# A change to a kernel

A Trainium2 kernel in raw Bass for eight cores. Each change is traced through the code before it is run; then its result is given, and at the end why.

## The inputs

From the reference program:

~~~python
kernel_name = 'mk_perceiver_d1_seqx_r4_2c4d3d'
~~~

The reference program's inputs, by name, type and shape, before any split over the cores:

~~~text
x: float32 [32, 64, 256]
ctx_1024: float32 [32, 1601, 256]
fside_1x16xSxS2_0: float32 [1, 16, 64, 1601]
L0_xattn_wq: float32 [256, 16, 16]
L0_xattn_bq: float32 [16, 16]
L0_xattn_wk: float32 [256, 16, 16]
L0_xattn_bk: float32 [16, 16]
L0_xattn_wv: float32 [256, 16, 16]
L0_xattn_bv: float32 [16, 16]
L0_xattn_wo: float32 [16, 16, 256]
L0_xattn_bo: float32 [256]
L0_attn_Wq: float32 [256, 2048]
L0_attn_Wk: float32 [256, 256]
L0_attn_Wv: float32 [256, 256]
L0_attn_Wg: float32 [256, 96]
L0_attn_Wo: float32 [2048, 256]
L0_ffn_W_router: float32 [256, 8]
L0_ffn_b_router: float32 [8]
L0_ffn_W1: float32 [8, 256, 1024]
L0_ffn_b1: float32 [8, 1024]
L0_ffn_W2: float32 [8, 1024, 256]
L0_ffn_b2: float32 [8, 256]
~~~

## The kernel

This version passes the check below. Parts that the changes do not touch are left out, as marked.

~~~python
from contextlib import ExitStack
import numpy as np
import concourse.bass as bass
from concourse import mybir
F32 = mybir.dt.float32
F32R = mybir.dt.float32r
ALU = mybir.AluOpType
ACT = mybir.ActivationFunctionType
AX = mybir.AxisListType
P = 128
NCORES = 8
B_ALL, LQ, D = 32, 64, 256
B = B_ALL // NCORES
S = 1601
TOK = B * LQ
NT = TOK // P
KC = D // P
EPS = 1e-5
LOWEST = -3.0e38
BANK = 512
H, HD = 16, 16
NPAIR = H // 2
PR = 2 * HD
NR, QR, QS_PARTS = 4, 32, 4
GROUPS = 2 * LQ // QR
ROUNDS = KC * GROUPS
NCHUNK, NROUND = B * KC, B * ROUNDS
SP = S + 1
COLS = [(0, 384), (384, 384), (768, 384), (1152, 450)]
THIRDS = [(0, 768), (768, 1152), (1152, SP)]
NTHIRD = len(THIRDS)
NCOL = len(COLS)
ST = -(-S // P)
LAST = S - (ST - 1) * P
TB = -(-ST // 2)
KEYS_KEPT, SLOTS, TOTALS = 3, 6, 2 * ROUNDS
SUM_TILES = (range(0, 7), range(7, ST))
PARTS = [(k, slice(*of)) for of in THIRDS for k in range(KC)]
FIRST_EVENTS = {0: [("k", 1, 0), ("k", 1, 1), ("v", 0)], 1: [("v", 1), ("v", 2), ("k", 1, 2)], 2: [("k", 1, 3), ("v", 3), ("v", 4)],
                3: [("v", 5), ("v", 6)]}
EVENTS = {4: [("k", 0, 0), ("k", 0, 1), ("v", 0)], 5: [("k", 0, 2)], 6: [("k", 0, 3), ("v", 1)], 7: [("v", 2), ("k", 1, 0)],
          8: [("k", 1, 1), ("k", 1, 2), ("k", 1, 3)], 9: [("v", 3)], 10: [("v", 4)], 11: [("v", 5), ("v", 6)]}
LAST_EVENTS = {4: [("k", 0, 0), ("k", 0, 1), ("v", 0)], 5: [("k", 0, 2), ("v", 1)], 6: [("k", 0, 3), ("v", 2)],
               7: [("k", 1, 0), ("k", 1, 1)], 8: [("k", 1, 2), ("v", 3)], 9: [("k", 1, 3), ("v", 4)], 10: [("v", 5), ("v", 6)]}
HIGH_AT = {3: 1, 4: 2}
FIRST_SPLITS = {2: ["high0"], 3: ["high1", "low0"], 4: ["low2", "low3"], 5: ["low4", "low5"]}
FIRST_LOW_ON_VECTOR = (3, 1)
SPLITS = {1: ["high0", "high1"], 2: ["low0"], 3: ["low1"], 4: ["low2", "low3"], 5: ["low4", "low5"]}
EVENTS_OF_BATCH = KC * NCOL + TB
IN_THREE = (B - 1) * EVENTS_OF_BATCH
BEFORE_SCORES = 2
NH, KV, DH = 32, 4, 64
GH = NH // KV
QC = NH * DH // P
CH = GH // 2
UNITS = NT * KV
RING = 4
HEADS_OUT_AT, NORM_SUMS_AT, NORM_AT = (0, 1), (1, 1), (2, 1)
ZERO_AT, ROOT_AT, TWICE_AT = (3, 1), (2, 0), (4, 1)
TURN_NORMED_AT, KEEP_NORMED_AT = (2, 1), (2, 1)
FILL_AT = {(3, 1): [(0, 0), (0, 1)], (4, 0): [(1, 0), (1, 1)], (4, 1): [(2, 0), (2, 1)], (5, 1): [(3, 0), (3, 1)], (6, 1): [(4, 0), (4, 1)],
           (7, 0): [(5, 0), (5, 1)], (ROUNDS, 2): [(6, 0)], (ROUNDS, 3): [(6, 1)]}
KEEP_AT = {(3, 1): [0], (4, 1): [1, 2], (6, 1): [3], (7, 0): [4], (ROUNDS, 1): [5], (ROUNDS, 3): [6]}
GATES_AT, MASK_AT = (ROUNDS, 1), (6, 1)
FIRST_SCORES_AT, FIRST_TOPS_AT, FIRST_EXPS_AT, FIRST_SCALE_AT = {(7, 1): 0, (ROUNDS, 0): 1}, {(7, 1): 0, (ROUNDS, 1): 1}, {(ROUNDS, 0): 0, (ROUNDS, 1): 1}, (ROUNDS, 3)
IN_HALVES = (UNITS - 2, UNITS - 1)
REST = []
FILL_AFTER = {1: [0, 1], 2: [2, 3, 4], 3: [5, 6]}
PROJECTED = max(FILL_AFTER) + 1
FIRST_SUMS_AT, FIRST_NORM_AT, TURN_FIRST_AT, KEEP_FIRST_AT = KV + 2, KV + 3, KV + 4, KV + 5
SUM_STEPS = 2
LN = 3
MASKED = -1.0e30
NE, FF = 8, 1024
FC = FF // P
UPB = FC // 2
RAW_H = 4
class Region:
    def __init__(self, at, end):
        self.at, self.end = at, end
class Phase:
    def __init__(self, sync, gpsimd, tensor, scalar, vector, done=None):
        self.sync, self.gpsimd, self.tensor, self.scalar, self.vector, self.done = sync, gpsimd, tensor, scalar, vector, done or {}
class Shared:
    pass
def in_order(b):
    events = LAST_EVENTS if b == B - 1 else EVENTS
    return [("k", 0, j) for j in range(NCOL)] * (b == 0) + sum((FIRST_EVENTS if b == 0 else events).values(), [])
def thirds_of(event):
    at, end = (COLS[event[2]][0], sum(COLS[event[2]])) if event[0] == "k" else (2 * event[1] * P, min((2 * event[1] + 2) * P, SP))
    return [i for i, (first, stop) in enumerate(THIRDS) if at < stop and first < end]
def rows_of(t):
    return P if t < ST - 1 else LAST
# ... lines 94 to 103 left out
        last = nc.vector.tensor_scalar(xn[:, j, :], x_all[:, j, :], mv[:, j, 0:1], std[:, j:j + 1],
                                       ALU.subtract, ALU.mult)
    return last
def layer_norm_root(pool, nc, std, minus_half, chain, std_ready):
    pool.wait_ge(chain, 2 * NT + 1)
    nc.gpsimd.tensor_tensor(std[:, :], std[:, :], minus_half[:, :], ALU.pow).then_inc(std_ready, 1)
def cross_attention(nc, dram, sb, bank, sem, keep):
    ident, heads, x_all, bo_x = keep.ident, keep.heads, keep.x_all, keep.bo_x
    early, scored, late = keep.early, keep.scored, keep.late
# ... lines 113 to 119 left out
    keep.when_projected = Region(keep.early_again.at, early.at)
    keep.when_split = Region(early.at - 2 * 4 * KC * D, early.at)
    KT = sb(early, "KT", [P, KEYS_KEPT, ST, QS_PARTS, QR])
    keep.when_keys_used, keep.always = Region(keep.when_projected.end, early.at), Region(early.at, early.end)
    bias = sb(scored, "bias", [P, ROUNDS, NR, ST * QR])
    V = [sb(late, f"V{r}", [P, ST, D]) for r in range(2)]
    probs = [sb(late, f"probs{r}", [P, NR, ST * QR]) for r in range(2)]
    PT = sb(late, "PT", [P, SLOTS // 2, 2, NR, ST * QR])
    QM = sb(late, "QM", [P, KC, B, 2, LQ])
# ... lines 129 to 142 left out
    score_bank, proj_bank, out_bank, small_bank = bank[0:4], [bank[4], bank[5], bank[7]], bank[6], bank[7]
# ... lines 144 to 152 left out
    p_filled, p_kept = sem("c_projected"), sem("c_projection_kept")
# ... lines 154 to 158 left out
    def before_projection(b, event):
        return b * EVENTS_OF_BATCH + in_order(b).index(event)
    def projected(b, event):
        return before_projection(b, event) + 1
    def bank_of(b, event):
        n = before_projection(b, event)
        return proj_bank[n % 3 if n < IN_THREE else (n - IN_THREE) % 2]
    def last_in_its_bank(n):
        return n - (3 if n < IN_THREE + 2 else 2)
    def last_of_third(b, i):
        return max(b * EVENTS_OF_BATCH + n + 1 for n, event in enumerate(in_order(b)) if i in thirds_of(event))
    def keys_of(n):
        return KT[:, (n + 1) % KEYS_KEPT, :, :, :]
    def tiles_of(f):
        return range(2 * f, min(2 * f + 2, ST))
    def slot_of(R):
        return R % SLOTS
    def turned_for(n, rows, r, t):
        first = GROUPS * n % SLOTS // 2
        pairs = PT[0:rows, first:first + 2] if first + 2 <= SLOTS // 2 else PT[0:rows, 0:SLOTS // 2:SLOTS // 2 - 1]
        return pairs[:, :, :, r, t * QR:(t + 1) * QR]
    def place_of_group(n, g):
        return g if GROUPS * n % SLOTS // 2 + 2 <= SLOTS // 2 else (g + 2) % GROUPS
    def events_at(R):
        b, s = divmod(R, ROUNDS)
        found = [(0, event) for event in FIRST_EVENTS.get(R, [])]
        for of, at in ((b + 1, s), (b, s + ROUNDS)):
            if 0 < of < B:
                found += [(of, event) for event in (LAST_EVENTS if of == B - 1 else EVENTS).get(at, [])]
        return found
    def sync(sp, meanwhile):
        chunked = lambda ap: ap.rearrange("(k p) n -> p k n", p=P)
        def load_context(b, third):
            if b:
                sp.wait_ge(p_filled, last_of_third(b - 1, third))
            for i, (k, cols) in list(enumerate(PARTS))[third * KC:(third + 1) * KC]:
                sp.dma_start(raw_c[:, k, cols], dram["ctxT"][b, k, :, cols]).then_inc(c_loaded[i], 16)
        def load_bias(n):
            sp.dma_start(bias[:, n, :, :], dram["bias"][n]).then_inc(bias_loaded[n], 16)
# ... lines 198 to 219 left out
        for b in range(2, B):
            for third in range(NTHIRD):
                load_context(b, third)
            meanwhile(sp, b)
    def gpsimd(pool, meanwhile):
        def context_low(b, i):
            k, cols = PARTS[i]
            pool.wait_ge(c_high[i // KC], KC * b + i % KC + 1)
            nc.gpsimd.tensor_tensor(cT[1][:, k, cols], raw_c[:, k, cols], cT[0][:, k, cols].bitcast(F32),
                                    ALU.subtract).then_inc(c_ready, 1)
        def context_high(b, i):
            k, cols = PARTS[i]
            pool.wait_ge(c_loaded[i], 16 * (b + 1))
            nc.gpsimd.tensor_copy(cT[0][:, k, cols], raw_c[:, k, cols]).then_inc(c_high[i // KC], 1)
        nc.gpsimd.memset(keep.minus_half[:, :], -0.5).then_inc(half_ready, 1)
        pool.wait_ge(half_ready, 1)
        nc.gpsimd.memset(KT[:, :, ST - 1, :, :], 0.0).then_inc(pads_zeroed, 1)
        layer_norm_root(pool, nc, std, keep.minus_half, chain, std_ready)
        pool.wait_ge(normed, 1)
# ... lines 239 to 241 left out
        def move_tops(R):
            pool.wait_ge(s_read, NR * (R + 1))
            if R >= 2:
                pool.wait_ge(neg_ready, R - 1)
            for a in range(QS_PARTS):
                if a:
                    pool.wait_ge(tops_moved, QS_PARTS * R + a)
                nc.gpsimd.tensor_copy(by_quarter[R % 2][:, a, :], top[R % 2][a * QR:(a + 1) * QR, :]).then_inc(tops_moved, 1)
        def spread_tops(R):
            pool.wait_ge(neg_ready, R + 1)
            pool.wait_ge(tops_moved, QS_PARTS * (R + 1))
            if R >= 2:
                pool.wait_ge(exp_done, NR * (R - 1))
            for a in range(QS_PARTS):
                if a:
                    pool.wait_ge(neg_spread, QS_PARTS * R + a)
                nc.gpsimd.tensor_copy(neg_max[R % 2][a * QR:(a + 1) * QR, :], neg_row[R % 2][:, :]).then_inc(neg_spread, 1)
        def split_context(b, what):
            i = int(what[-1])
            if what[:-1] == "high":
                context_high(b, i)
                pool.wait_ge(c_high[i // KC], KC * b + i % KC + 1)
            else:
                context_low(b, i)
                pool.wait_ge(c_ready, NTHIRD * KC * b + max(i, b == 1) + 1)
# ... lines 267 to 280 left out
        def three(to, left, right):
            todo = [(k, x, y) for k in range(KC) for x, y in ((0, 0), (0, 1), (1, 0))]
            for i, (k, x, y) in enumerate(todo):
                last = nc.tensor.matmul(to, left(k, x), right(k, y), start=(i == 0), stop=(i == len(todo) - 1))
            return last
# ... lines 286 to 352 left out
        def fold_heads(n):
            pe.wait_ge(out_read, n + 1)
            if n == 0:
                pe.wait_ge(late_loaded, 3 * 16)
            for g in range(GROUPS):
                nc.tensor.matmul(out_bank[g * QR:(g + 1) * QR, folded_at], raw_out[n % 2][:, place_of_group(n, g), :],
                                 fold[:, g // 2, :], start=True, stop=True)
            for g in range(GROUPS):
                last = nc.tensor.matmul(out_bank[g * QR:(g + 1) * QR, sums_at], same_query[:, :],
                                        total[:, (GROUPS * n + g) % TOTALS, :], start=True, stop=True)
            last.then_inc(folded, 1)
        def turn_heads(b):
            pe.wait_ge(scaled, KC * (b + 1))
            nc.tensor.transpose(out_bank[:, heads_at], by_query[:, :, :], ident[:, :]).then_inc(ct_turned, 1)
# ... lines 367 to 415 left out
    def scalar(act, meanwhile):
        def context_high(b, i):
            k, cols = PARTS[i]
            act.wait_ge(c_loaded[i], 16 * (b + 1))
            nc.scalar.copy(cT[0][:, k, cols], raw_c[:, k, cols]).then_inc(c_high[i // KC], 1)
        def keep_projected(b, event):
            act.wait_ge(p_filled, projected(b, event))
            if event[0] == "k":
                c, (at, n) = event[1], COLS[event[2]]
# ... lines 425 to 438 left out
        def keep_queries(c, h2):
            nc.scalar.activation(QM[:, c, :, h2, :], small_bank[:, c * TOK:(c + 1) * TOK].rearrange("p (b q) -> p b q", b=B), ACT.Identity,
                                 bias=bqm[:, c, h2:h2 + 1], scale=qmask[:, h2:h2 + 1]).then_inc(q_kept, 1)
        def wait_largest(R):
            act.wait_ge(neg_spread, QS_PARTS * (R + 1))
            if R >= TOTALS:
                act.wait_ge(folded, (R - TOTALS) // GROUPS + 1)
        def exponential(R, r):
            nc.scalar.activation(probs[R % 2][:, r, :], probs[R % 2][:, r, :], ACT.Exp, bias=neg_max[R % 2][:, r:r + 1],
                                 accum_out=total[:, R % TOTALS, r:r + 1]).then_inc(exp_done, 1)
        def keep_product(n):
            act.wait_ge(summed, n + 1)
            if n >= 2:
                act.wait_ge(folded, n - 1)
            nc.scalar.copy(raw_out[n % 2][:, :, :], out_bank[:, 0:P].rearrange("p (g q) -> p g q", g=GROUPS)).then_inc(out_read, 1)
        def step(R):
            n, g = divmod(R, GROUPS)
# ... lines 456 to 479 left out
        act.wait_ge(xT_filled, 1)
        nc.scalar.copy(xnT[:, :, :], out_bank[:, :].rearrange("p (k t) -> p k t", k=KC)).then_inc(xT_kept, 1)
        for i in range(NTHIRD * KC):
            context_high(0, i)
# ... lines 484 to 497 left out
    def vector(dve, meanwhile):
        def logits(R, r):
            if R < ROUNDS and r == 0:
                dve.wait_ge(bias_loaded[R], 16)
            if R >= 2 and r == 0:
                dve.wait_ge(turned, 2 * (R - 1))
            dve.wait_ge(s_filled, NR * R + r + 1)
            nc.vector.tensor_tensor_reduce(probs[R % 2][:, r, :], score_bank[r][:, 0:ST * QR], bias[:, R % ROUNDS, r, :], 1.0, LOWEST,
                                           ALU.add, ALU.max, top[R % 2][:, r:r + 1]).then_inc(s_read, 1)
        def largest(R):
            dve.wait_ge(tops_moved, QS_PARTS * (R + 1))
            if R >= 2:
                dve.wait_ge(neg_spread, QS_PARTS * (R - 1))
            nc.vector.tensor_reduce(neg_row[R % 2][:, :], by_quarter[R % 2][:, :, :].rearrange("q a r -> q r a"),
                                    AX.X, ALU.max, negate=True).then_inc(neg_ready, 1)
        def turn(R, half):
            parts = slice(half * NR // 2, (half + 1) * NR // 2)
            dve.wait_ge(exp_done, NR * R + parts.stop)
            if R >= SLOTS and half == 0:
                dve.wait_ge(summed, (R - SLOTS) // GROUPS + 1)
            nc.vector.transpose(PT[:, slot_of(R) // 2, slot_of(R) % 2, parts, :].rearrange("p r q -> p (r q)"),
                                probs[R % 2][:, parts, :].rearrange("p r q -> p (r q)")).then_inc(turned, 1)
        def scale_heads(n):
            b, c = divmod(n, KC)
            dve.wait_ge(folded, n + 1)
            nc.vector.reciprocal(inverse[:, :], out_bank[:, sums_at]).then_inc(inverted, 1)
            dve.wait_ge(inverted, n + 1)
            if c == 0 and b:
                dve.wait_ge(ct_turned, b)
            nc.vector.tensor_tensor(by_query[:, NR * c:NR * (c + 1), :], out_bank[:, folded_at].rearrange("p (r d) -> p r d", r=NR),
                                    inverse[:, :].rearrange("p (r x) -> p r x", x=1).to_broadcast([P, NR, HD]),
                                    ALU.mult).then_inc(scaled, 1)
        def keep_heads(b):
            dve.wait_ge(ct_turned, b + 1)
            nc.vector.tensor_tensor(heads[:, :, b * LQ:(b + 1) * LQ], out_bank[:, heads_at].rearrange("p (h q) -> p h q", h=2),
                                    bv[:, :].rearrange("p (h x) -> p h x", x=1).to_broadcast([P, 2, LQ]), ALU.add).then_inc(ct_ready, 1)
        def step(R):
            n, g = divmod(R, GROUPS)
# ... lines 536 to 550 left out
        def split_weights(w, raw, arrived, want, step_before):
            dve.wait_ge(arrived, want)
            nc.vector.tensor_copy(w[0][:, :, :], raw[:, :, :]).then_inc(w_step, 1)
            dve.wait_ge(w_step, step_before + 1)
            nc.vector.tensor_tensor(w[1][:, :, :], raw[:, :, :], w[0][:, :, :].bitcast(F32), ALU.subtract).then_inc(w_step, 1)
        dve.wait_ge(x_loaded, 16)
        layer_norm(dve, nc, x_all, stats, mv, std, xn, chain, std_ready).then_inc(normed, 1)
# ... lines 558 to 561 left out
        def context_low(b, i):
            k, cols = PARTS[i]
            dve.wait_ge(c_high[i // KC], KC * b + i % KC + 1)
            nc.vector.tensor_tensor(cT[1][:, k, cols], raw_c[:, k, cols], cT[0][:, k, cols].bitcast(F32),
                                    ALU.subtract).then_inc(c_ready, 1)
        for i in range(NTHIRD * KC):
            context_low(0, i)
# ... lines 569 to 572 left out
        meanwhile(dve, ROUNDS, 0)
        turn(NROUND - 1, 1)
        dve.wait_ge(late_loaded, 3 * 16)
        meanwhile(dve, ROUNDS, 1)
        scale_heads(NCHUNK - 1)
        meanwhile(dve, ROUNDS, 2)
        keep_heads(B - 1)
        meanwhile(dve, ROUNDS, 3)
    done = {"split": (w_step, 4), "first_heads": (ct_ready, B // 2), "first_kept": (p_kept, IN_THREE), "summed": (summed, NCHUNK), "heads": (ct_ready, B), "projected": (p_filled, EVENTS_OF_BATCH * B), "kept": (p_kept, EVENTS_OF_BATCH * B),
            "scored": (s_read, NR * NROUND), "keys": (s_filled, NR * GROUPS * (NCHUNK - 1))}
    return Phase(sync, gpsimd, tensor, scalar, vector, done)
def gated_attention(nc, dram, sb, bank, sem, keep, cross):
    x_all, CT, ident = keep.x_all, keep.heads, keep.ident
    projected, stacked, always, scored = keep.when_projected, keep.when_keys_used, keep.always, keep.scored_again
    where = [projected, scored]
    wo_x, wk = sb(always, "wo_x", [P, KC, D]), sb(keep.when_split, "a_wk", [P, KC, KV * 2 * DH])
    wv, wg = sb(projected, "a_wv", [P, KC, KV * DH]), sb(projected, "a_wg", [P, KC, NH * 3])
    wq, wo = sb(projected, "a_wq", [P, KC, NH * DH]), sb(scored, "a_wo", [P, QC, D])
    where_normed = [keep.late, scored]
    xn = [sb(where_normed[j], f"a_xn{j}", [P, D]) for j in range(NT)]
    xnT = [sb(where_normed[j], f"a_xnT{j}", [P, KC, P]) for j in range(NT)]
    xn_twice = [sb(where[j], f"xn_twice{j}", [P, KC, 2, 2, LQ]) for j in range(NT)]
    KB = [sb(where[j], f"a_KB{j}", [P, KV, 2, 2, LQ]) for j in range(NT)]
    VB = [sb(where[j], f"a_VB{j}", [P, 2, KV, 2, DH]) for j in range(NT)]
    raw_causal, causal = sb(stacked, "raw_causal", [P, GH * LQ]), sb(stacked, "causal", [P, GH * LQ], F32R)
    QT = [sb((stacked, scored)[j], f"a_QT{j}", [P, QC, P]) for j in range(NT)]
    A = [sb(scored, f"A{r}", [P, GH, LQ]) for r in range(RING)]
    AT = [sb(scored, f"AT{r}", [P, CH, 2, LQ]) for r in range(2)]
    OT = [sb(scored, f"OT{r}", [P, CH, 2, LQ]) for r in range(2)]
    ident_r, at_last = sb(always, "ident_r", [P, P], F32R), sb(always, "at_last", [P, 1])
    stats = [sb(always, f"a_stats{j}", [P, 6]) for j in range(NT)]
    mv, std = [sb(always, f"a_mv{j}", [P, 2]) for j in range(NT)], [sb(always, f"a_std{j}", [P, 1]) for j in range(NT)]
    neg_top = [sb(always, f"a_neg_top{r}", [P, GH]) for r in range(RING)]
    total = [sb(always, f"a_total{r}", [P, GH]) for r in range(RING)]
    gate = [sb(always, f"gate{j}", [P, NH * 3]) for j in range(NT)]
    gate_near, gate_mean = sb(always, "gate_near", [P, NT, NH]), sb(always, "gate_mean", [P, NT, NH])
    score_bank, turn_bank, fill_bank, out_bank, h_bank, wo_bank = bank[0:2], bank[2:4], bank[4:6], bank[6], bank[7], bank[7]
    FILLS = [("k", 0), ("q", 0), ("g", 0), ("q", 1), ("v", 0), ("q", 2), ("q", 3)]
    ON_ACT = {("k", 0), ("q", 0), ("g", 0), ("v", 0), ("q", 3)}
    wk_loaded, wg_loaded, wv_loaded = sem("a_wk_loaded"), sem("a_wg_loaded"), sem("a_wv_loaded")
    wq_loaded, late_loaded = [sem(f"a_wq_loaded{i}") for i in range(3)], sem("a_late_loaded")
    wo_x_loaded, wo_loaded, mask_ready, zeroed = sem("wo_x_loaded"), sem("wo_loaded"), sem("mask_ready"), sem("a_zeroed")
    h_filled, h_added = sem("h_filled"), sem("h_added")
    chain, std_ready, normed = sem("a_chain"), sem("a_std_ready"), sem("a_normed")
    xT_filled, xT_kept, twice_ready = sem("a_xT_filled"), sem("a_xT_kept"), sem("twice_ready")
    p_filled, kept_act, kept_dve = sem("p_filled"), sem("p_kept_act"), sem("p_kept_dve")
    gate_step, gate_ready = sem("gate_step"), sem("gate_ready")
    s_filled, top_ready, exp_done = sem("a_s_filled"), sem("a_top_ready"), sem("a_exp_done")
    sum_step, A_ready = sem("a_sum_step"), sem("A_ready")
    exp_half, A_half = sem("a_exp_half"), sem("A_half")
    t_filled, t_kept, o_filled, o_kept = sem("a_t_filled"), sem("a_t_kept"), sem("o_filled"), sem("o_kept")
    w_filled, w_added = sem("w_filled"), sem("w_added")
    def kept_before(j, n, on_act):
        return sum((x in ON_ACT) == on_act for x in FILLS * j + FILLS[:n])
    def wait_kept(eng, j, n):
        on_act = FILLS[n] in ON_ACT
        eng.wait_ge(kept_act if on_act else kept_dve, kept_before(j, n + 1, on_act))
    def fill_at(j, n):
        return fill_bank[(j * len(FILLS) + n) % 2]
    def meanwhile_sync(sp, b):
        chunked = lambda ap: ap.rearrange("(k p) n -> p k n", p=P)
        of_kv, of_next, rest = slice(0, GH * DH), slice(GH * DH, 2 * GH * DH), slice(2 * GH * DH, NH * DH)
        if b == 1:
            sp.dma_start(wo_x[:, :, :], chunked(dram["wo_x"])).then_inc(wo_x_loaded, 16)
            sp.dma_start(at_last[:, :], dram["at_last"]).then_inc(late_loaded, 16)
            sp.wait_ge(*cross["split"])
            sp.dma_start(wk[:, :, :], chunked(dram["a_wk"])).then_inc(wk_loaded, 16)
        if b == B - 1:
            sp.wait_ge(*cross["projected"])
            sp.dma_start(wq[:, :, of_kv], chunked(dram["a_wq"])[:, :, of_kv]).then_inc(wq_loaded[0], 16)
            sp.dma_start(wg[:, :, :], chunked(dram["a_wg"])).then_inc(wg_loaded, 16)
# ... lines 644 to 648 left out
            sp.wait_ge(*cross["summed"])
            sp.dma_start(wo[:, :, :], chunked(dram["a_wo"])).then_inc(wo_loaded, 16)
    def zero(pool, j):
        nc.gpsimd.memset(KB[j][:, :, :, :, :], 0.0).then_inc(zeroed, 1)
        nc.gpsimd.memset(VB[j][:, :, :, :, :], 0.0).then_inc(zeroed, 1)
    def twice(pool, j):
        pool.wait_ge(xT_kept, j + 1)
        for half in range(2):
            last = nc.gpsimd.tensor_copy(xn_twice[j][:, :, :, half, :], xnT[j][:, :, :].rearrange("p k (b s) -> p k b s", s=LQ))
        last.then_inc(twice_ready, 1)
    def meanwhile_gpsimd(pool, a, f):
        if (a, f) == ZERO_AT:
            pool.wait_ge(*cross["projected"])
            zero(pool, 0)
            pool.wait_ge(zeroed, 2)
        if (a, f) == ROOT_AT:
            norm_root(pool, 0)
            pool.wait_ge(std_ready, 1)
        if (a, f) == TWICE_AT:
            twice(pool, 0)
            pool.wait_ge(twice_ready, 1)
    def gpsimd(pool):
        pool.wait_ge(*cross["scored"])
        zero(pool, 1)
        norm_root(pool, 1)
        twice(pool, 1)
    def heads_out(pe, j):
        if j == 0:
            pe.wait_ge(*cross["first_heads"])
            pe.wait_ge(*cross["first_kept"])
        pe.wait_ge(wo_x_loaded, 16)
        to = h_bank
        for k in range(KC):
            last = nc.tensor.matmul(to[:, 0:D], CT[:, k, j * P:(j + 1) * P], wo_x[:, k, :], start=(k == 0), stop=(k == KC - 1))
        last.then_inc(h_filled, 1)
    def turn_normed(pe, j):
        pe.wait_ge(normed, j + 1)
        to = h_bank
        for k in range(KC):
            last = nc.tensor.transpose(to[:, D + k * P:D + (k + 1) * P], xn[j][:, k * P:(k + 1) * P], ident[:, :])
        last.then_inc(xT_filled, 1)
    def project(pe, j, n, part):
        kind, i = FILLS[n]
        to = fill_at(j, n)
        if part == 0:
# ... lines 694 to 707 left out
            elif j:
                wait_kept(pe, j - 1, n - 2 + len(FILLS))
        if kind == "q" or kind == "k":
            w = wq if kind == "q" else wk
# ... lines 712 to 722 left out
        if part == 1:
            last.then_inc(p_filled, 1)
    def scores(pe, m):
        j, kv = m // KV, m % KV
        if m == 0:
            pe.wait_ge(mask_ready, 2)
            pe.wait_ge(*cross["scored"])
        if m >= 2:
            pe.wait_ge(exp_done, m - 1)
        if kv == 0:
            wait_kept(pe, j, FILLS.index(("k", 0)))
        wait_kept(pe, j, FILLS.index(("q", kv)))
        to = score_bank[m % 2]
        nc.tensor.matmul(to[:, :], ident_r[:, :], causal[:, :], start=True, stop=False, skip_group_check=True)
# ... lines 737 to 742 left out
    def turn(pe, m):
        if m >= 2:
            pe.wait_ge(t_kept, m - 1)
        for c in range(CH):
            if m in IN_HALVES and c == 0:
                pe.wait_ge(A_half, IN_HALVES.index(m) + 1)
            elif c == (CH // 2 if m in IN_HALVES else 0):
                pe.wait_ge(A_ready, m + 1)
            last = nc.tensor.transpose(turn_bank[m % 2][:, c * P:(c + 1) * P], A[m % RING][:, 2 * c:2 * c + 2, :], ident[:, :])
        last.then_inc(t_filled, 1)
    def weigh(pe, m):
        j, kv = m // KV, m % KV
        if kv == 0:
            wait_kept(pe, j, FILLS.index(("v", 0)))
        pe.wait_ge(t_kept, m + 1)
        if m:
            pe.wait_ge(o_kept, m)
        for half in range(2):
            last = nc.tensor.matmul(out_bank[:, half * CH * LQ:(half + 1) * CH * LQ],
                                    VB[j][:, half, kv, :, :], AT[m % 2][:, :, half, :], start=True, stop=True)
        last.then_inc(o_filled, 1)
    def gated_out(pe, m):
        j, kv = m // KV, m % KV
        pe.wait_ge(o_kept, m + 1)
        if m == 0:
            pe.wait_ge(wo_loaded, 16)
        elif kv == 0:
            pe.wait_ge(w_added, j)
        for c in range(CH):
            last = nc.tensor.matmul(wo_bank[:, 0:D], OT[m % 2][:, c, :, :], wo[:, kv * CH + c, :],
                                    start=(kv == 0 and c == 0), stop=(kv == KV - 1 and c == CH - 1))
        last.then_inc(w_filled, 1)
    def meanwhile_tensor(pe, a, f):
        if (a, f) == HEADS_OUT_AT:
            heads_out(pe, 0)
        if (a, f) == TURN_NORMED_AT:
            turn_normed(pe, 0)
        for n, part in FILL_AT.get((a, f), []):
            project(pe, 0, n, part)
        if (a, f) in FIRST_SCORES_AT:
            scores(pe, FIRST_SCORES_AT[a, f])
    def tensor(pe, meanwhile):
        pe.wait_ge(*cross["heads"])
        heads_out(pe, 1)
        for i in REST:
            for part in range(2):
# ... lines 789 to 792 left out
        for n in range(1, UNITS + 2):
# ... lines 794 to 811 left out
            meanwhile(pe, n)
    def keep_projection(eng, j, n, copy):
        kind, i = FILLS[n]
        src = fill_at(j, n)
        eng.wait_ge(p_filled, j * len(FILLS) + n + 1)
        if kind == "q":
            if (j, i) == (0, 0):
# ... lines 819 to 828 left out
    def keep_on_vector(dve, j, n):
        keep_projection(dve, j, n, lambda o, s, by: nc.vector.tensor_scalar(o, s, by, None, ALU.mult)).then_inc(kept_dve, 1)
    def keep_on_scalar(act, j, n):
        if FILLS[n][0] == "g":
            act.wait_ge(p_filled, j * len(FILLS) + n + 1)
            nc.scalar.activation(gate[j][:, :], fill_at(j, n)[:, 0:NH * 3], ACT.Exp, scale=-1.0).then_inc(kept_act, 1)
        else:
            keep_projection(act, j, n, lambda o, s, by: nc.scalar.activation(o, s, ACT.Copy, scale=by)).then_inc(kept_act, 1)
    def norm_sums(dve, j):
        if j == 0:
            dve.wait_ge(keep.bo_added, 1)
        dve.wait_ge(h_filled, j + 1)
        nc.vector.tensor_tensor(x_all[:, j, :], h_bank[:, 0:D], x_all[:, j, :], ALU.add).then_inc(h_added, 1)
        dve.wait_ge(h_added, j + 1)
        nc.vector.bn_stats(stats[j][:, :], x_all[:, j, :]).then_inc(chain, 1)
        dve.wait_ge(chain, LN * j + 1)
        nc.vector.bn_aggr(mv[j][:, :], stats[j][:, :]).then_inc(chain, 1)
        dve.wait_ge(chain, LN * j + 2)
        nc.vector.tensor_scalar(std[j][:, :], mv[j][:, 1:2], EPS, None, ALU.add).then_inc(chain, 1)
    def norm_root(pool, j):
        pool.wait_ge(chain, LN * (j + 1))
        nc.gpsimd.tensor_tensor(std[j][:, :], std[j][:, :], keep.minus_half[:, 0:1], ALU.pow).then_inc(std_ready, 1)
    def norm(dve, j):
        dve.wait_ge(std_ready, j + 1)
        nc.vector.tensor_scalar(xn[j][:, :], x_all[:, j, :], mv[j][:, 0:1], std[j][:, :], ALU.subtract, ALU.mult).then_inc(normed, 1)
    def keep_normed(act, j):
        act.wait_ge(xT_filled, j + 1)
        nc.scalar.copy(xnT[j][:, :, :], h_bank[:, D:2 * D].rearrange("p (k t) -> p k t", k=KC)).then_inc(xT_kept, 1)
    def gates(dve, j):
        wait_kept(dve, j, FILLS.index(("g", 0)))
        nc.vector.tensor_scalar(gate[j][:, :], gate[j][:, :], 1.0, None, ALU.add).then_inc(gate_step, 1)
        dve.wait_ge(gate_step, 2 * j + 1)
        nc.vector.reciprocal(gate[j][:, :], gate[j][:, :]).then_inc(gate_step, 1)
        dve.wait_ge(gate_step, 2 * j + 2)
        dve.wait_ge(late_loaded, 2 * 16)
        by_kind = gate[j][:, :].rearrange("p (h k) -> p h k", k=3)
        nc.vector.tensor_tensor(gate_near[:, j, :], by_kind[:, :, 1], by_kind[:, :, 2], ALU.add).then_inc(gate_ready, 1)
        nc.vector.tensor_scalar(gate_mean[:, j, :], by_kind[:, :, 0], at_last[:, 0:1], None, ALU.mult).then_inc(gate_ready, 1)
    def tops(dve, m):
        r = m % RING
        dve.wait_ge(s_filled, m + 1)
        if m >= RING:
            dve.wait_ge(exp_done, m - RING + 1)
        nc.vector.tensor_reduce(neg_top[r][:, :], score_bank[m % 2][:, :].rearrange("p (h s) -> p h s", h=GH),
                                AX.X, ALU.max, negate=True).then_inc(top_ready, 1)
    def exponentials(act, m, part):
        r = m % RING
# ... lines 876 to 886 left out
    def scale(dve, m, part=None):
        r, j, kv = m % RING, m // KV, m % KV
        heads_from, n = ((part or 0) * CH, GH if part is None else CH)
        before = SUM_STEPS * (m + len([u for u in IN_HALVES if u < m]) + (part or 0))
        sums = total[r][:, heads_from:heads_from + n]
        if part == 0:
            dve.wait_ge(exp_half, IN_HALVES.index(m) + 1)
        else:
            dve.wait_ge(exp_done, m + 1)
        nc.vector.reciprocal(sums, sums).then_inc(sum_step, 1)
        dve.wait_ge(sum_step, before + 1)
        if kv == 0:
            dve.wait_ge(gate_ready, 2 * (j + 1))
        nc.vector.tensor_tensor(sums, sums, gate_near[:, j, kv * GH + heads_from:kv * GH + heads_from + n], ALU.mult).then_inc(sum_step, 1)
        dve.wait_ge(sum_step, before + SUM_STEPS)
        for h in range(heads_from, heads_from + n):
            last = nc.vector.tensor_scalar(A[r][:, h, :], A[r][:, h, :], total[r][:, h:h + 1],
                                           gate_mean[:, j, kv * GH + h:kv * GH + h + 1], ALU.mult, ALU.add)
        if heads_from + n == GH:
            last.then_inc(A_ready, 1)
        else:
            last.then_inc(A_half, 1)
    def keep_turned(act, m):
        act.wait_ge(t_filled, m + 1)
        if m >= 2:
            act.wait_ge(o_filled, m - 1)
        nc.scalar.copy(AT[m % 2][:, :, :, :], turn_bank[m % 2][:, :].rearrange("p (c b t) -> p c b t", c=CH, b=2)).then_inc(t_kept, 1)
    def keep_out(act, m):
        act.wait_ge(o_filled, m + 1)
        if m >= 2:
            act.wait_ge(w_filled, m - 1)
        nc.scalar.copy(OT[m % 2][:, :, :, :].rearrange("p c b t -> p b c t"),
                       out_bank[:, :].rearrange("p (b c t) -> p b c t", b=2, c=CH)).then_inc(o_kept, 1)
    def add_out(dve, j):
        dve.wait_ge(w_filled, KV * (j + 1))
        nc.vector.tensor_tensor(x_all[:, j, :], wo_bank[:, 0:D], x_all[:, j, :], ALU.add).then_inc(w_added, 1)
    def meanwhile_vector(dve, a, f):
        if (a, f) == NORM_SUMS_AT:
            norm_sums(dve, 0)
        if (a, f) == NORM_AT:
            norm(dve, 0)
        for n in KEEP_AT.get((a, f), []):
            if FILLS[n] not in ON_ACT:
                keep_on_vector(dve, 0, n)
        if (a, f) == GATES_AT:
            gates(dve, 0)
        if (a, f) == MASK_AT:
            dve.wait_ge(late_loaded, 2 * 16)
            nc.vector.tensor_copy(causal[:, :], raw_causal[:, :]).then_inc(mask_ready, 1)
# ... lines 936 to 940 left out
    def vector(dve, meanwhile):
# ... lines 942 to 948 left out
        for n in range(1, UNITS + 2):
            if n + 1 < UNITS:
                if n + 1 == KV:
                    gates(dve, 1)
                if n + 1 == IN_HALVES[0]:
                    scale(dve, n + 1, 0)
                    tops(dve, n + 2)
                    scale(dve, n + 1, 1)
                    scale(dve, n + 2, 0)
                elif n + 1 == IN_HALVES[1]:
                    scale(dve, n + 1, 1)
                else:
                    scale(dve, n + 1)
                    tops(dve, n + 2)
            for i in FILL_AFTER.get(n, []):
                if FILLS[i] not in ON_ACT:
                    keep_on_vector(dve, 1, i)
            if n == KV + 1:
                add_out(dve, 0)
            meanwhile(dve, n)
        add_out(dve, 1)
    def meanwhile_scalar(act, a, f):
        if (a, f) == KEEP_NORMED_AT:
            keep_normed(act, 0)
        for n in KEEP_AT.get((a, f), []):
            if FILLS[n] in ON_ACT:
                keep_on_scalar(act, 0, n)
        if (a, f) in FIRST_EXPS_AT:
            for part in range(2):
                exponentials(act, FIRST_EXPS_AT[a, f], part)
    def scalar(act, meanwhile):
        keep_turned(act, 0)
        keep_normed(act, 1)
# ... lines 982 to 1009 left out
def experts(nc, dram, out, sb, bank, sem, keep, cross, gated):
# ... lines 1011 to 1018 left out
    wr, br, which = sb(small, "wr", [P, KC, NE]), sb(small, "br", [P, NE]), sb(small, "which", [P, NE])
# ... lines 1020 to 1044 left out
    def b2_place(e, j):
        return NT * max(2 * e - 1, 0) + j
    def share_place(e, j):
        return NT * min(2 * e + 2, 2 * NE - 1) + j
    def down_to(e, j):
        return bank[6][:, 0:D] if e == NE - 1 and j else down_bank[e % 2][:, j * D:(j + 1) * D]
    def sync(sp):
        def load_weights(e, n):
            if e == 2:
                sp.wait_ge(*((down_filled, NT) if n else (up_filled, UPB)))
            elif e > 2:
                sp.wait_ge(w_low[n], e - 2)
            sp.dma_start(raws[n][e % 2][:, :, :], dram[names[n]][e].rearrange("(k p) f -> p k f", p=P)).then_inc(raw_loaded[n][e % 2], 16)
# ... lines 1058 to 1080 left out
    def weights_low(eng, engine, e, n):
        w = ws[n][e % 2]
        eng.wait_ge(w_high[n], e)
        engine.tensor_tensor(w[1][:, :, :], raws[n][e % 2][:, :, :], w[0][:, :, :].bitcast(F32), ALU.subtract).then_inc(w_low[n], 1)
    def norm_sums(dve, j):
        done, count = gated["added"]
        dve.wait_ge(done, count - (NT - 1 - j))
        nc.vector.bn_stats(stats[j][:, :], x_all[:, j, :]).then_inc(chain, 1)
        dve.wait_ge(chain, LN * j + 1)
        nc.vector.bn_aggr(mv[j][:, :], stats[j][:, :]).then_inc(chain, 1)
        dve.wait_ge(chain, LN * j + 2)
        nc.vector.tensor_scalar(std[j][:, :], mv[j][:, 1:2], EPS, None, ALU.add).then_inc(chain, 1)
    def norm_root(pool, j):
        pool.wait_ge(chain, LN * (j + 1))
        nc.gpsimd.tensor_tensor(std[j][:, :], std[j][:, :], keep.minus_half[:, 0:1], ALU.pow).then_inc(std_ready, 1)
    def norm(dve, j):
        dve.wait_ge(std_ready, j + 1)
        nc.vector.tensor_scalar(xn[:, j, :], x_all[:, j, :], mv[j][:, 0:1], std[j][:, :], ALU.subtract, ALU.mult).then_inc(normed, 1)
    turned = lambda j, k: turn_bank[(j + k) % 2][:, j * TOK:j * TOK + P]
    of_tile = lambda to, j, k: to[:, k, j * P:(j + 1) * P]
    def turn_normed(pe, j):
        pe.wait_ge(normed, j + 1)
        for k in range(KC):
            nc.tensor.transpose(turned(j, k), xn[:, j, k * P:(k + 1) * P], ident[:, :]).then_inc(xT_filled, 1)
    def keep_whole(act, j):
        for k in range(KC):
            act.wait_ge(xT_filled, KC * j + k + 1)
            nc.scalar.copy(of_tile(xnT, j, k), turned(j, k)).then_inc(xT_kept, 1)
    def keep_high(act, j):
        for k in range(KC):
            nc.scalar.copy(of_tile(allT[0], j, k), turned(j, k)).then_inc(xT_high, 1)
    def keep_low(dve, j):
        for k in range(KC):
            dve.wait_ge(xT_high, KC * j + k + 1)
            nc.vector.tensor_tensor(of_tile(allT[1], j, k), turned(j, k), of_tile(allT[0], j, k).bitcast(F32), ALU.subtract).then_inc(all_kept, 1)
    def meanwhile_tensor(pe, n):
        if n == TURN_FIRST_AT:
            turn_normed(pe, 0)
    def meanwhile_scalar(act, n):
        if n == KEEP_FIRST_AT:
            keep_whole(act, 0)
            keep_high(act, 0)
            weights_high(act, nc.scalar.copy, 1, 0)
    def meanwhile_vector(dve, n):
        if n == FIRST_SUMS_AT:
            norm_sums(dve, 0)
        if n == FIRST_NORM_AT:
            norm(dve, 0)
        if n == KEEP_FIRST_AT:
            keep_low(dve, 0)
    def gpsimd(pool):
        norm_root(pool, 0)
        norm_root(pool, 1)
    def route(pe, j):
        pe.wait_ge(loaded, 64)
        pe.wait_ge(xT_kept, KC * (j + 1))
        for k in range(KC):
            last = nc.tensor.matmul(route_bank[:, j * NE:(j + 1) * NE], xnT[:, k, j * P:(j + 1) * P], wr[:, k, :],
                                    start=(k == 0), stop=(k == KC - 1))
        last.then_inc(r_filled, 1)
    def tensor(pe):
        def up_whole(j, q):
            for half in range(2):
                f, at = 2 * q + half, half * TOK + j * P
                for k in range(KC):
                    last = nc.tensor.matmul(up_bank[q][:, at:at + P], raw_w1[0][:, k, f * P:(f + 1) * P], of_tile(xnT, j, k),
                                            start=(k == 0), stop=(k == KC - 1))
            return last
# ... lines 1149 to 1157 left out
        def three(to, left, right, n_k):
            todo = [(k, x, y) for k in range(n_k) for x, y in ((0, 0), (0, 1), (1, 0))]
            for i, (k, x, y) in enumerate(todo):
                last = nc.tensor.matmul(to, left(k, x), right(k, y), start=(i == 0), stop=(i == len(todo) - 1))
            return last
        def up(e):
            r = e % 2
            if e == 1:
                pe.wait_ge(all_kept, KC * NT)
            pe.wait_ge(w_low[0], e)
            for q in range(UPB):
                pe.wait_ge(up_read, UPB * (e - 1) + q + 1)
                for half in range(2):
                    f = 2 * q + half
                    last = three(up_bank[q][:, half * TOK:(half + 1) * TOK], lambda k, x: w1[r][x][:, k, f * P:(f + 1) * P],
                                 lambda k, y: allT[y][:, k, :], KC)
                last.then_inc(up_filled, 1)
        def down_whole():
            pe.wait_ge(raw_loaded[1][0], 16)
            pe.wait_ge(up_read, UPB)
            for j in range(NT):
                for f in range(FC):
                    last = nc.tensor.matmul(down_to(0, j), h_whole[:, f, j * P:(j + 1) * P], raw_w2[0][:, f, :],
                                            start=(f == 0), stop=(f == FC - 1))
                last.then_inc(down_filled, 1)
# ... lines 1183 to 1204 left out
    def weights_high(eng, copy, e, n):
        eng.wait_ge(raw_loaded[n][e % 2], 16 * (e // 2 + 1))
        if e > 2:
            eng.wait_ge(*((down_filled, NT * (e - 1)) if n else (up_filled, UPB * (e - 1))))
        copy(ws[n][e % 2][0][:, :, :], raws[n][e % 2][:, :, :]).then_inc(w_high[n], 1)
# ... lines 1210 to 1212 left out
        def relu_whole():
            for q in range(UPB):
                act.wait_ge(up_filled, q + 1)
                for half in range(2):
                    last = nc.scalar.activation(h_whole[:, 2 * q + half, :], up_bank[q][:, half * TOK:(half + 1) * TOK], ACT.Relu,
                                                bias=b1[:, 0, 2 * q + half:2 * q + half + 1])
                last.then_inc(up_read, 1)
# ... lines 1220 to 1252 left out
        at = 1 + 2 * NT
# ... lines 1254 to 1277 left out
        def h_low(e):
            r = e % 2
            for q in range(UPB):
                dve.wait_ge(up_read, UPB * e + q + 1)
                nc.vector.tensor_tensor(hT[r][1][:, 2 * q:2 * q + 2, :], h_raw[q][:, :, :],
                                        hT[r][0][:, 2 * q:2 * q + 2, :].bitcast(F32), ALU.subtract).then_inc(h_kept, 1)
        def to_x(n, j, source, e):
            if n >= NT:
                dve.wait_ge(added, n - NT + 1)
            nc.vector.scalar_tensor_tensor(x_all[:, j, :], source, share[:, e * NT + j:e * NT + j + 1], x_all[:, j, :],
                                           ALU.mult, ALU.add).then_inc(added, 1)
        def add_b2(e):
            for j in range(NT):
                to_x(b2_place(e, j), j, b2[:, e, :], e)
        def add_share(e):
            for j in range(NT):
                dve.wait_ge(down_filled, NT * e + (j + 1 if e == NE - 1 else NT))
                to_x(share_place(e, j), j, down_to(e, j), e)
# ... lines 1296 to 1313 left out
def build_program(nc, dram, out):
    with ExitStack() as ctx:
        SIZE = nc.sbuf_bytes_remaining() if callable(nc.sbuf_bytes_remaining) else nc.sbuf_bytes_remaining
        SIZE = SIZE // 128 * 128 - 256
        arena = ctx.enter_context(nc.sbuf_tensor("arena", [P, SIZE // 4], F32))
        base = nc.sbuf_base - SIZE
        def region(at, size):
            return Region(at, at + size)
        def sb(where, name, shape, dt=F32):
            size = -(-4 * int(np.prod(shape[1:])) // 32) * 32
            assert where.at + size <= where.end, (name, where.at + size - where.end)
            tensor = nc.alloc_sbuf_tensor_at(name, shape, dt, offset=where.at)
            where.at += size
            return tensor
        EARLY, SCORED, WEIGHTS = 62400, 53248, 65536
        kept = region(base, 7168)
        early = region(kept.end, EARLY)
        scored = region(early.end, SCORED)
        late = region(scored.end, base + SIZE - scored.end)
        at = lambda r, skip=0: region(r.at + skip, r.end - r.at - skip)
        keep = Shared()
        keep.early, keep.scored, keep.late = early, scored, late
        keep.early_again, keep.scored_again = at(early), at(scored)
        keep.early_last, keep.scored_last, keep.late_again, keep.small = at(early), at(scored), at(late), at(late, WEIGHTS)
        keep.ident, keep.heads = sb(kept, "ident", [P, P]), sb(kept, "heads", [P, KC, TOK])
        keep.minus_half = sb(kept, "minus_half", [P, NT])
        keep.x_all, keep.bo_x = sb(kept, "x_all", [P, NT, D]), sb(kept, "bo_x", [P, D])
        V1 = late.at + 4 * ST * D
        keep.starting = region(V1, 4 * ST * D)
        bank = [ctx.enter_context(nc.psum_tensor(f"bank{n}", [P, BANK], F32)) for n in range(8)]
        sem = lambda name: ctx.enter_context(nc.semaphore(name))
        keep.bo_added = sem("bo_added")
# ... lines 1346 to 1350 left out
        def _(sp):
            cross.sync(sp, meanwhile.sync)
            ffn.sync(sp)
        @block.gpsimd
        def _(pool):
            cross.gpsimd(pool, meanwhile.gpsimd)
            gated.gpsimd(pool)
            ffn.gpsimd(pool)
        @block.tensor
        def _(pe):
            cross.tensor(pe, meanwhile.tensor)
            gated.tensor(pe, between.tensor)
            ffn.tensor(pe)
        @block.scalar
        def _(act):
            cross.scalar(act, meanwhile.scalar)
            gated.scalar(act, between.scalar)
            ffn.scalar(act)
        @block.vector
        def _(dve):
            cross.vector(dve, meanwhile.vector)
            gated.vector(dve, between.vector)
            ffn.vector(dve)
SPLIT = ("x", "ctxT")
def laid_out(inputs):
# ... lines 1376 to 1381 left out
    r = {
# ... lines 1383 to 1410 left out
        "causal": np.tile(np.where(query[:, None] >= np.arange(LQ)[None, :], f(0), f(MASKED)), (1, GH)),
        "at_last": np.where(query == LQ - 1, f(1 / LQ), f(0))[:, None],
        "which": np.tile(np.arange(NE, dtype=f), (P, 1)),
    }
    return {k: c(v) for k, v in r.items()}
def kernel(**inputs):
# ... lines 1417 to 1422 left out
    dram = {name: nc.dram_tensor("in_" + name, of_core(name, 0).shape, mybir.dt.from_np(v.dtype), kind="ExternalInput").ap()
            for name, v in arrays.items()}
    out = nc.dram_tensor("out", (TOK, D), F32, kind="ExternalOutput").ap()
# ... lines 1426 to 1430 left out
~~~

## The check

Each version is built for the chip and then run in the instruction-level simulator with its race detector on. The run must end, and the outputs must be finite and agree with the reference within bounds. A version can fail by a data race, a semaphore race, a deadlock, NaN or inf, wrong values, a read of memory that it has not written, or a refusal by the build. The simulator fills memory that was never written with NaN and refuses most reads of bytes that still belong to an earlier tile. The race detector takes semaphore waits and drains, with what follows from them, as order. Queue order serves between TensorE's matmuls and transposes, except in the row-tile case below; on another engine it does not order a compute instruction's write after an earlier compute instruction's read, whatever the distance. It also counts as data races, when nothing orders them, two engines on one PSUM bank and 32-partition quadrant, reads included; two matmuls from different row tiles of one tiling mode into one bank and quadrant; and two Pool instructions in which different Q7 cores both read or both write the same 16 partitions, the cores being counted from each operand's start partition. A wait on an engine's compute instruction covers its earlier compute instructions. Most reads of SBUF or PSUM bytes last written under another tensor's name are refused, padding included.

## Change 1, to the kernel above

~~~diff
--- before.py
+++ after.py
@@ -55,6 +55,9 @@
 CH = GH // 2
 UNITS = NT * KV
 RING = 4
+WO_PIECE = 2
+WO_ORDER = [2, 3, 4, 5, 6, 7, 0, 1]
+FFN_SIZE = 75776
 HEADS_OUT_AT, NORM_SUMS_AT, NORM_AT = (0, 1), (1, 1), (2, 1)
 ZERO_AT, ROOT_AT, TWICE_AT = (3, 1), (2, 0), (4, 1)
 TURN_NORMED_AT, KEEP_NORMED_AT = (2, 1), (2, 1)
@@ -585,6 +588,7 @@
     x_all, CT, ident = keep.x_all, keep.heads, keep.ident
     projected, stacked, always, scored = keep.when_projected, keep.when_keys_used, keep.always, keep.scored_again
     where = [projected, scored]
+    scored_start = scored.at
     wo_x, wk = sb(always, "wo_x", [P, KC, D]), sb(keep.when_split, "a_wk", [P, KC, KV * 2 * DH])
     wv, wg = sb(projected, "a_wv", [P, KC, KV * DH]), sb(projected, "a_wg", [P, KC, NH * 3])
     wq, wo = sb(projected, "a_wq", [P, KC, NH * DH]), sb(scored, "a_wo", [P, QC, D])
@@ -598,7 +602,14 @@
     QT = [sb((stacked, scored)[j], f"a_QT{j}", [P, QC, P]) for j in range(NT)]
     A = [sb(scored, f"A{r}", [P, GH, LQ]) for r in range(RING)]
     AT = [sb(scored, f"AT{r}", [P, CH, 2, LQ]) for r in range(2)]
-    OT = [sb(scored, f"OT{r}", [P, CH, 2, LQ]) for r in range(2)]
+    OT = [sb(scored, f"OT{r}", [P, CH, 2, LQ], F32R) for r in range(2)]
+    late_end = Region(keep.late_again.at + FFN_SIZE, keep.late.end)
+    wo_high = [sb((stacked, late_end)[h >= 3], f"a_wo_high{h}", [P, WO_PIECE, D], F32R) for h in range(QC // WO_PIECE)]
+    wo_low = sb(Region(scored_start, scored_start + 4 * QC * D), "a_wo_low", [P, QC, D], F32R)
+    low_start = keep.when_split.end - 4 * KC * KV * 2 * DH
+    keys_read = Region(low_start, keep.when_split.end)
+    OT_low = [sb(keys_read, f"OT_low{r}", [P, CH, 2, LQ], F32R) for r in range(2)]
+    OT_whole = sb(Region(low_start, low_start + 4 * CH * 2 * LQ), "OT_whole", [P, CH, 2, LQ])
     ident_r, at_last = sb(always, "ident_r", [P, P], F32R), sb(always, "at_last", [P, 1])
     stats = [sb(always, f"a_stats{j}", [P, 6]) for j in range(NT)]
     mv, std = [sb(always, f"a_mv{j}", [P, 2]) for j in range(NT)], [sb(always, f"a_std{j}", [P, 1]) for j in range(NT)]
@@ -622,6 +633,7 @@
     exp_half, A_half = sem("a_exp_half"), sem("A_half")
     t_filled, t_kept, o_filled, o_kept = sem("a_t_filled"), sem("a_t_kept"), sem("o_filled"), sem("o_kept")
     w_filled, w_added = sem("w_filled"), sem("w_added")
+    wo_high_ready, wo_low_ready, o_low = sem("wo_high_ready"), sem("wo_low_ready"), sem("o_low")
     def kept_before(j, n, on_act):
         return sum((x in ON_ACT) == on_act for x in FILLS * j + FILLS[:n])
     def wait_kept(eng, j, n):
@@ -672,6 +684,14 @@
         zero(pool, 1)
         norm_root(pool, 1)
         twice(pool, 1)
+        pool.wait_ge(wo_loaded, 16)
+        for i, h in enumerate(WO_ORDER):
+            of = slice(h * WO_PIECE, (h + 1) * WO_PIECE)
+            if h < CH // WO_PIECE:
+                pool.wait_ge(w_filled, 1)
+            nc.gpsimd.tensor_copy(wo_high[h][:, :, :], wo[:, of, :]).then_inc(wo_high_ready, 1)
+            pool.wait_ge(wo_high_ready, i + 1)
+            nc.gpsimd.tensor_tensor(wo_low[:, of, :], wo[:, of, :], wo_high[h][:, :, :].bitcast(F32), ALU.subtract).then_inc(wo_low_ready, 1)
     def heads_out(pe, j):
         if j == 0:
             pe.wait_ge(*cross["first_heads"])
@@ -757,6 +777,8 @@
         pe.wait_ge(t_kept, m + 1)
         if m:
             pe.wait_ge(o_kept, m)
+        if m > 1:
+            pe.wait_ge(o_low, m - 1)
         for half in range(2):
             last = nc.tensor.matmul(out_bank[:, half * CH * LQ:(half + 1) * CH * LQ],
                                     VB[j][:, half, kv, :, :], AT[m % 2][:, :, half, :], start=True, stop=True)
@@ -768,9 +790,19 @@
             pe.wait_ge(wo_loaded, 16)
         elif kv == 0:
             pe.wait_ge(w_added, j)
+        if m == 0:
+            for c in range(CH):
+                last = nc.tensor.matmul(wo_bank[:, 0:D], OT_whole[:, c, :, :], wo[:, c, :], start=(c == 0), stop=False)
+            last.then_inc(w_filled, 1)
+            return
+        pe.wait_ge(wo_low_ready, max(WO_ORDER.index((kv * CH + c) // WO_PIECE) for c in range(CH)) + 1)
+        pe.wait_ge(o_low, m)
         for c in range(CH):
-            last = nc.tensor.matmul(wo_bank[:, 0:D], OT[m % 2][:, c, :, :], wo[:, kv * CH + c, :],
-                                    start=(kv == 0 and c == 0), stop=(kv == KV - 1 and c == CH - 1))
+            at = kv * CH + c
+            high, low = wo_high[at // WO_PIECE][:, at % WO_PIECE, :], wo_low[:, at, :]
+            for i, (x, y) in enumerate(((OT, high), (OT, low), (OT_low, high))):
+                last = nc.tensor.matmul(wo_bank[:, 0:D], x[m % 2][:, c, :, :], y, start=(kv == 0 and c == 0 and i == 0),
+                                        stop=(kv == KV - 1 and c == CH - 1 and i == 2))
         last.then_inc(w_filled, 1)
     def meanwhile_tensor(pe, a, f):
         if (a, f) == HEADS_OUT_AT:
@@ -915,8 +947,17 @@
         act.wait_ge(o_filled, m + 1)
         if m >= 2:
             act.wait_ge(w_filled, m - 1)
-        nc.scalar.copy(OT[m % 2][:, :, :, :].rearrange("p c b t -> p b c t"),
+        if m == 0:
+            act.wait_ge(p_filled, len(FILLS) + 1)
+        nc.scalar.copy((OT[m % 2] if m else OT_whole)[:, :, :, :].rearrange("p c b t -> p b c t"),
                        out_bank[:, :].rearrange("p (b c t) -> p b c t", b=2, c=CH)).then_inc(o_kept, 1)
+    def keep_out_low(dve, m):
+        dve.wait_ge(o_kept, m + 1)
+        if m >= 2:
+            dve.wait_ge(w_filled, m - 1)
+        nc.vector.tensor_tensor(OT_low[m % 2][:, :, :, :].rearrange("p c b t -> p b c t"),
+                                out_bank[:, :].rearrange("p (b c t) -> p b c t", b=2, c=CH),
+                                OT[m % 2][:, :, :, :].bitcast(F32).rearrange("p c b t -> p b c t"), ALU.subtract).then_inc(o_low, 1)
     def add_out(dve, j):
         dve.wait_ge(w_filled, KV * (j + 1))
         nc.vector.tensor_tensor(x_all[:, j, :], wo_bank[:, 0:D], x_all[:, j, :], ALU.add).then_inc(w_added, 1)
@@ -963,6 +1004,8 @@
             for i in FILL_AFTER.get(n, []):
                 if FILLS[i] not in ON_ACT:
                     keep_on_vector(dve, 1, i)
+            if 1 < n <= UNITS:
+                keep_out_low(dve, n - 1)
             if n == KV + 1:
                 add_out(dve, 0)
             meanwhile(dve, n)
~~~

### Trace

1. The diff, hunk by hunk.
   - It adds the constants WO_PIECE, WO_ORDER and FFN_SIZE.
   - It saves scored_start.
   - OT becomes F32R. It adds wo_high (8 pieces), wo_low, OT_low (2) and OT_whole at fixed offsets.
   - It adds the semaphores wo_high_ready, wo_low_ready and o_low.
   - Pool splits wo into high and low.
   - weigh gains an o_low wait.
   - gated_out uses fp32 for m=0 and three F32R products afterwards.
   - keep_out redirects m=0 to OT_whole and gains a p_filled wait.
   - Vector gains keep_out_low for m=1..7.

2. Space in scored. The buffers are wo 16384, xn1 1024, xnT1 1024, xn_twice1 2048, KB1 4096, VB1 4096, QT1 8192, A 8192, AT 4096 and OT 4096. They sum to 53248, exactly SCORED. The dtype change adds nothing, because `sb` counts 4 bytes in any case.

3. Space in stacked. KT is 3·13·4·32·4 = 19968 bytes. raw_causal 2048, causal 2048, QT0 8192 and three wo_high pieces at 2048 each sum to 18432, so it fits. The index `(stacked, late_end)[h >= 3]` puts five pieces (10240) at late offset 75776, ending at 86016. The late region already holds V 26624, probs 13312, PT 39936, QM 4096, a_xn0 1024 and a_xnT0 1024. That is 86016 even without the unprinted buffers, so the end bound holds.

4. Size of the OT_low region. when_split has 2·4·2·256 = 4096 bytes. wk needs 4·2·4·2·64 = 4096, so low_start is wk's start. Two OT_low tiles of 2048 fill it. OT_whole covers the first 2048, the same bytes as OT_low[0].

5. Do the wo_high writes hit live KT bytes? Pool first passes `pool.wait_ge(*cross["scored"])`, which is every logits read. Those follow every score matmul that read KT. This closes for h=0..2.

6. Do h=3..7 hit live bytes in late?
   - h3 and h4 cover the PT tail. `wo_loaded` comes from a DMA issued after `sp.wait_ge(*cross["summed"])`, so the PT readers are finished.
   - h5 and h6 lie over QM at 79872..83968, if nothing unprinted sits earlier. QM's readers are the score matmuls, covered by scored.
   - h7, or a neighbour of it, may lie over a_xn0 and a_xnT0. PE reads xnT0 in the tile 0 fills up to (ROUNDS, 3). `twice(pool, 1)` waits for xT_kept 2, which follows xT_filled 2, and that is incremented by PE in gated.tensor after those fills. A wait on a compute instruction of an engine covers its earlier compute instructions, so this is ordered too.
   - Any cross-attention scratch after QM is covered the same way, since PE had waited for cross["heads"].

7. wo_low overlies wo exactly: wo is the first allocation in scored, and scored_start was taken before it. Is any piece of wo read after it becomes wo_low?
   - The copy reads wo piece h, then wo_high_ready i+1 is awaited. The subtraction reads wo and writes the same elements in place.
   - No later iteration touches that piece.
   - gated_out(0) reads wo rows 0..3, pieces 0 and 1. WO_ORDER puts these last, and `if h < CH // WO_PIECE` waits for w_filled 1. CH//WO_PIECE is 2.
   - All other units read only wo_high and wo_low, so no name mismatch is found.
   - All Pool operands of the wo split start at partition 0, so each core keeps its own partitions.

8. wo_low_ready counts. For m=1, at=4..7 gives pieces 2 and 3, indices 0 and 1, so it waits for 2. For m=3, pieces 6 and 7 give 6. For m=4, kv=0 with pieces 0 and 1 gives indices 6 and 7, so 8. For m=7, it waits for 6. Each count covers its pieces. The preceding wo_high copies are earlier Pool instructions, and explicitly awaited.

9. The wk bytes are overwritten by OT_whole in keep_out(0). wk's last reader is tile 1's k fill, which is fill number 8. The line is `act.wait_ge(p_filled, len(FILLS) + 1)`, that is 8. OT_low[1] covers the second half of wk and is first written by Vector for m=1. That waits for o_kept 2, incremented by a Scalar instruction after the p_filled wait, so it is ordered.

10. OT_whole against OT_low[0]. keep_out_low(2) waits for w_filled 1, the completion of gated_out(0), which read OT_whole. The F32R OT[0] is first written at m=2 and read at m=2 under the same name.

11. o_low is incremented once per m from 1, so after m it stands at m. weigh(2) waits for 1, weigh(7) waits for 6, and gated_out(m) waits for m. weigh(m) overwrites bank 6 only after both readers of m-1: o_kept m and o_low m-1. For m=1 the only reader is Scalar. Scalar and Vector reads of bank 6 are serialised, because keep_out_low waits for o_kept m+1, and the next Scalar read waits for o_filled, which comes after o_low. No PSUM collision.

12. Is the rewrite of OT[m%2] by Scalar ordered after Vector's read in keep_out_low(m-2)? Scalar waits for o_filled m+1. weigh(m) had waited for o_low m-1, which is later than that read. The PE readers are covered by w_filled m-1. OT_low's own rewrite also waits for w_filled m-1.

13. Deadlock: m=0. Scalar now waits for the k fill of tile 1 before incrementing o_kept 1. FILL_AFTER[1] starts with fill 0, and weigh(1) needs o_kept 1. The Tensor and Scalar loop bodies are left out. The loop bound UNITS+2, and add_out(0) at n=5 needing gated_out(3), fit weigh(n-1) and gated_out(n-2), with fills in iteration 1 before weigh(1). The fill needs xT_kept 2, which is earlier in its queue. No cycle shows.

14. Deadlock: Vector. At n, keep_out_low(n-1) needs o_kept n. It comes after scale(n+1) and tops(n+2). At n=5 it follows scale(6,·), tops(7) and scale(7,0), then add_out(0) needs w_filled 4, whose o_low 3 was given at n=4. At n=8 it handles m=7, and gated_out(7) follows. One way to a cycle would be Scalar placing keep_out(n-1) beyond its exponentials for a later unit whose tops come after keep_out_low(n-1) on Vector. The printed lines do not show this.

15. Pool. Its w_filled 1 wait depends on gated_out(0), which needs only wo_loaded and o_kept 1. ffn.gpsimd then waits on chain, and its std_ready is needed by Vector only from n=7. No loop back to the pieces appears.

16. Operands. keep_out_low has one PSUM input and one SBUF input, which is legal. Both F32R matmul operands are produced as F32R. The fp32 m=0 part starts the group with c==0, and m=1 continues without start. m=4 restarts at i==0 after w_added 1. The Trainium skill's PSUM page says the first matmul of a group clears the bits and later ones add, which this keeps. Three products drop only low×low, so values stay close.

17. The expert buffers. Their allocations are left out. Weights at 4·2·8192 = 65536 match WEIGHTS, and FFN_SIZE adds 10240 for small. weights_high(1, 0) at n=9 then writes below late offset 65536, clear of late_end. Whether some expert buffer filled before the gated stage ends lies over the early bytes at wk or the KT tail is not visible. This is the remaining risk.

18. Weighing. No printed line yields a fault. The riskiest new access is the overwrite of wk by OT_whole and OT_low, closed by the wait for p_filled 8. Next is the in-place wo_low, closed by w_filled 1 and WO_ORDER. The forecast is a pass, with residual doubt over hidden expert allocations (race or stale read) and hidden loop order.

Verdict before the run: it passes the check (chance of passing: 75 in 100).

### Result

The version passed the check.

## Why change 1 passed

A near version failed with a data race:

~~~text
RaceCondition: Single-core race (core 0)
WRITE(OT_whole_136) without proper synchronization with prior op READ(a_wk_98) which is PE instruction #1648, but this WRITE is only synchronized with PE instructions through #1647.
Prior Instruction I-2964 :  PE Matmult wait:S[p_kept_dve]>=2 out=[dt.float32@bank5_set:[[512, 128], [1, 128]]] in=[dt.float32@a_xnT1_106_set:[[256, 128], [1, 128]], dt.float32@a_wk_98_set:[[1024, 128], [1, 128]]] start_tensor_calc=True stop_tensor_calc=False tile_size=(128, 128) tile_position=(0, 0) 
[cut]
~~~

From that version to this one:

~~~diff
--- before.py
+++ after.py
@@ -607,6 +607,8 @@
     wo_high = [sb((stacked, late_end)[h >= 3], f"a_wo_high{h}", [P, WO_PIECE, D], F32R) for h in range(QC // WO_PIECE)]
     wo_low = sb(Region(scored_start, scored_start + 4 * QC * D), "a_wo_low", [P, QC, D], F32R)
-    OT_low = [sb(projected, f"OT_low{r}", [P, CH, 2, LQ], F32R) for r in range(2)]
-    OT_whole = sb(projected, "OT_whole", [P, CH, 2, LQ])
+    low_start = keep.when_split.end - 4 * KC * KV * 2 * DH
+    keys_read = Region(low_start, keep.when_split.end)
+    OT_low = [sb(keys_read, f"OT_low{r}", [P, CH, 2, LQ], F32R) for r in range(2)]
+    OT_whole = sb(Region(low_start, low_start + 4 * CH * 2 * LQ), "OT_whole", [P, CH, 2, LQ])
     ident_r, at_last = sb(always, "ident_r", [P, P], F32R), sb(always, "at_last", [P, 1])
     stats = [sb(always, f"a_stats{j}", [P, 6]) for j in range(NT)]
@@ -946,9 +948,11 @@
         if m >= 2:
             act.wait_ge(w_filled, m - 1)
+        if m == 0:
+            act.wait_ge(p_filled, len(FILLS) + 1)
         nc.scalar.copy((OT[m % 2] if m else OT_whole)[:, :, :, :].rearrange("p c b t -> p b c t"),
                        out_bank[:, :].rearrange("p (b c t) -> p b c t", b=2, c=CH)).then_inc(o_kept, 1)
     def keep_out_low(dve, m):
         dve.wait_ge(o_kept, m + 1)
-        if m >= 3:
+        if m >= 2:
             dve.wait_ge(w_filled, m - 1)
         nc.vector.tensor_tensor(OT_low[m % 2][:, :, :, :].rearrange("p c b t -> p b c t"),
~~~

The easiest break was reusing the bytes of `a_wk` for `OT_whole` and `OT_low`. `a_wk` is still the stationary input of tile 1's k projection, and nothing in `o_filled` 1 covers those matmuls. `keep_out(0)` now runs `act.wait_ge(p_filled, len(FILLS) + 1)`, that is 8. The eighth increment follows part 1 of `("k", 0)` for j = 1, so all reads of `a_wk` are complete.

The near version took `OT_whole` from `projected`, whose end coincides with that of `when_split`, where `a_wk` lies. It had no `p_filled` wait. Its message names WRITE(OT_whole_136) against READ(a_wk_98) by PE instruction #1648, with order only through #1647. That matmul writes bank5, which is `fill_at(1, 0)`, and reads `a_xnT1`.

This version places the tiles exactly on the 4096 bytes of `a_wk`. Vector's first `OT_low` write waits for `o_kept` 2, behind Scalar's `p_filled` wait. `OT_low[0]` now shares bytes with `OT_whole`, and `keep_out_low(2)` waits for `w_filled` 1, after `gated_out(0)`. `keep_out(2)` has the same wait before `o_kept` 3, so the change from `m >= 3` to `m >= 2` adds no order of its own.

The rule comes from the check and the message: queue order on PE does not order a Scalar write after a PE read; a covering wait does.

The trace in hindsight. The forecast was right. Step 9 decided it: it named the last reader of `a_wk`, the count 8 and the chain to Vector; step 10 closed the sharing of `OT_whole` with `OT_low[0]`. Steps 13 and 14 rested partly on left-out loop bodies, and step 17 on expert allocations and the definition of `ws` that are not printed. The pass settles for the checker that no deadlock, race or stale read arises there; it says nothing about the chip.

To carry over. When new tiles are laid over a weight buffer, find that buffer's last reader, the next tile's projection included, and check that the first writer waits for a count incremented after that read; then check the same for tiles sharing bytes among themselves.
